# A change to a kernel

A Trainium2 kernel in raw Bass. Each change is traced through the code before it is run; then its result is given, and at the end why.

## The inputs

From the reference program:

~~~python
kernel_name = 'mk_flamingo_gated_d4_seqx_r8_b0d937'
~~~

The reference program's inputs, by name, type and shape:

~~~text
x: float32 [4, 256, 256]
ctx_1024: float32 [4, 256, 128]
g_xattn: float32 [4]
g_ffn: float32 [4]
L0_xattn_in_proj_w: float32 [256, 128]
L0_xattn_conv_w: float32 [256, 4]
L0_xattn_conv_b: float32 [256]
L0_xattn_x_proj_w: float32 [40, 256]
L0_xattn_dt_proj_w: float32 [256, 8]
L0_xattn_dt_proj_b: float32 [256]
L0_xattn_A_log: float32 [256, 16]
L0_xattn_D: float32 [256]
L0_ffn_w_gate: float32 [1024, 256]
L0_ffn_w_up: float32 [1024, 256]
L0_ffn_w_down: float32 [256, 1024]
L1_xattn_Wq: float32 [256, 2048]
L1_xattn_Wk: float32 [128, 2048]
L1_xattn_Wv: float32 [128, 2048]
L1_xattn_Wo: float32 [2048, 256]
L1_xattn_gq: float32 [128]
L1_xattn_gk: float32 [128]
L1_ffn_gate_w: float32 [16, 256]
L1_ffn_expert_gate_up: float32 [16, 352, 256]
L1_ffn_expert_down: float32 [16, 256, 176]
L1_ffn_shared_gate_up: float32 [1408, 256]
L1_ffn_shared_down: float32 [256, 704]
L1_ffn_shared_gate_vec: float32 [1, 256]
L2_xattn_Wq: float32 [128, 128]
L2_xattn_bq: float32 [128]
L2_xattn_Wk: float32 [128, 128]
L2_xattn_bk: float32 [128]
L2_ffn_W1: float32 [1024, 256]
L2_ffn_W2: float32 [256, 1024]
L2_ffn_W3: float32 [1024, 256]
L3_xattn_Wq: float32 [128, 128]
L3_xattn_bq: float32 [128]
L3_xattn_Wk: float32 [128, 128]
L3_xattn_bk: float32 [128]
L3_ffn_gate_weight: float32 [8, 256]
L3_ffn_gate_up_weights: float32 [8, 352, 256]
L3_ffn_down_weights: float32 [8, 256, 176]
L3_ffn_shared_gate_up: float32 [704, 256]
L3_ffn_shared_down: float32 [256, 352]
~~~

## The kernel

This version passes the check below. Parts that the changes do not touch are left out, as marked.

~~~python
def flamingo_kernel(nc, dram, out):
    import concourse.bass as bass
    from concourse import mybir
    from contextlib import ExitStack
    f32, bf16, f32r = mybir.dt.float32, mybir.dt.bfloat16, mybir.dt.float32r
    ALU, ACT = mybir.AluOpType, mybir.ActivationFunctionType
    AX = mybir.AxisListType.X
    P = 128
    DM, TOK, HALF = 256, 1024, 512
    NT, TH = TOK // P, HALF // P
    KC = DM // P
    NS = 16
# ... lines 13 to 18 left out
    NJ = {1: -(-I1 // P), 2: I2 // P, 3: -(-I3 // P)}
    GU, WJ = 2 * KC * P, 2 * KC * P + DM
# ... lines 21 to 27 left out
    def place(region, name, shape, dt=f32):
        size = 2 if dt == bf16 else 4
        for n in shape[1:]:
            size *= n
        size = -(-size // 64) * 64
        t = nc.alloc_sbuf_tensor_at(name, shape, dt, offset=at[region])
# ... lines 34 to 75 left out
    f2w = place("A2", "f2_w", [P, NJ[2], WJ])
# ... lines 77 to 80 left out
    aw = [place(f"AW{l}", f"am_w{n}{l}", [P, P]) for l in (2, 3) for n in "qk"]
# ... lines 82 to 88 left out
    f1b = place("B1", "f1_wb", [P, NJ[1] - J1A, WJ])
# ... lines 90 to 112 left out
    m_xw = place("Bm", "m_x_w", [P, 2, XW])
    m_dtw = place("Bm", "m_dtw", [XW, DM])
    zr, zb = ([place("Bm", f"m_z_{n}{h}", [P, TH]) for h in range(2)] for n in ("scale", "bias"))
    xq = [place("Bf", f"q_x{h}", [P, TH, DM], bf16) for h in range(2)]
    xqa = place("Bf", "q_xa", [P, TH, DM])
    xqT = [place("Bf", f"q_xT{h}", [P, KC, HALF], bf16) for h in range(2)]
    sg0 = [place("Bf", f"q_sg{i}", [P, I0]) for i in range(2)]
    h0 = [place("Bf", f"q_h{i}", [P, I0]) for i in range(2)]
    h0a = [place("Bf", f"q_ha{i}", [P, I0]) for i in range(2)]
    hq = place("Bf", "q_hq", [P, I0], bf16)
    hqT = place("Bf", "q_hqT", [P, I0 // P, P], bf16)
    at["W"] = max(at["B1"], at["B3"], at["Bm"], at["Bf"])
    at["W0"] = at["Wd"] = at["W1"] = at["W2"] = at["W4"] = at["W"]
    w0q = [place("W0", f"w0_quant{i}", [P, KC * I0], bf16) for i in range(3)]
    w_values = place("Wd", "w_abs_values", [P, KC * I0])
    wvT = place("W0", "a1_wvT", [P, HEADS // 2, P])
    sel_bc = place("W0", "sel_bc", [96, 2 * NS, P], bf16)
    wo = place("W0", "a1_wo", [P, HEADS // 2, DM])
    du = [du0, place("W0", "m_du1", [P, 2, HALF])]
    Pm = [place("W1", f"a_P{i}", [P, TH, DM]) for i in range(2)]
    PTh = place("W1", "a_PT_hi", [P, 2, HALF], f32r)
    qh, ql = ([place("W1", f"a_qT_{n}{i}", [P, HALF], f32r) for i in range(2)] for n in ("hi", "lo"))
    kh, kl = (place("W1", f"a_kT_{n}", [P, HALF], f32r) for n in ("hi", "lo"))
    ah, al = (place("W1", f"a_AC_{n}", [P, HALF], f32r) for n in ("hi", "lo"))
    at["qsq"] = at["W1"]
    qsq = place("W1", "a_qsq", [P, HALF])
    xTa = [place("W1", f"a_xT_{n}1", [P, KC, HALF], f32r) for n in ("hi", "lo")]
    rk, rks, rqs, nb, mx, rs, ri = (place("W1", f"a_{n}", [P, TH]) for n in
                                    ("rk", "k_sum", "q_sum", "neg_max", "max", "row_sum", "row_inv"))
    rq = [place("W1", f"a_rq{i}", [P, TH]) for i in range(2)]
    rks0, rk0 = (place("W1", f"a_{n}0", [P, 4 * TH]) for n in ("k_sum", "rk"))
    KB = HEADS2 - TH + 1
    ktok = [place("B1a", f"a_k_tok{i}", [P, TH, 4, P]) for i in range(2)]
    ctkh = place("B1a", "a_ctx_tok_hi", [P, NT, P], f32r)
    PTl = place("B1a", "a_PT_lo", [P, 2, HALF], f32r)
    voh, vol = ([place("B1a", f"a_wvo_{n}{i}", [P, DM], f32r) for i in range(2)] for n in ("hi", "lo"))
    at["B1r"] = at["B1a"]
    at["B1a"] = max(at["B1a"], at["Bf"])
    wkh = place("B1a", "a_wk_hi", [P, HEADS * P], f32r)
    wkl = place("WK", "a_wk_lo", [P, HEADS * P], f32r)
    ch, cl = (place("B1a", f"a_ctxT_{n}", [P, TOK], f32r) for n in ("hi", "lo"))
    AQ = KC * P
    awh, awl = ([place(r, f"a_w_{n}{i}", [P, AQ], f32r) for i, r in enumerate(rs_)] for n, rs_ in (("hi", ("B1a", "B1a")), ("lo", ("B1a", "W1"))))
    assert at["B1a"] <= at["B1"]
    sg = [place("W2", f"f_silu{i}", [P, HALF]) for i in range(2)]
    hh, hl = ([place("W2", f"f_h_{n}{i}", [P, HALF], f32r) for i in range(2)] for n in ("hi", "lo"))
    wgh, wgl = ([place("W2", f"f_wgu_{n}{i}", [P, GU], f32r) for i in range(2)] for n in ("hi", "lo"))
    wdh, wdl = ([place("W2", f"f_wd_{n}{i}", [P, DM], f32r) for i in range(3)] for n in ("hi", "lo"))
    def router_buffers(region, tag):
        return tuple(place(region, f"r_{n}{tag}", shape, dt) for n, shape, dt in
                     (("logits", [P, TH, 24], f32), ("probs", [P, TH, 24], f32),
                      ("replaced", [P, TH, 24], f32), ("top", [P, TH, 8], f32), ("weights", [P, TH, 24], f32), ("columns", [P, 4, TH], f32)))
    routing = router_buffers("W2", "")
    at["W2"] = max(at["W2"], at["qsq"])
    cmbT = place("W2", "r_weights_T", [24, HALF])
    routed_rows = {(l, h): nc.dram_tensor(f"r_rows{l}{h}", (24, HALF), f32, kind="Internal").ap() for l in (1, 3) for h in range(2)}
    xTl1 = place("W2", "x_norm_T1_lo", [P, KC, HALF], f32r)
    first_routing = router_buffers("B1r", "_first")
    assert at["B1r"] <= at["Bf"]
    aP = place("W2", "am_P", [P, DM])
    am = place("W2", "am_cols", [P, 8])
    aqk = [place("W2", f"am_{n}", [P, HALF]) for n in "qk"]
    xTp = [(xTh, xTl), (xTh1, xTl1)]
    SOFTPLUS = [(dA[0], dBu[0], hC[0]), (hst0, dBu[1], hC[1])]
    bc_mid = [Bs[h][0:96, 0:256].bitcast(bf16) for h in range(2)]
    c_gate, c_cw, c_cb, c_dtb, c_al, c_D, c_gq, c_gk, c_b = 0, 8, 16, 18, 20, 52, 54, 55, 56
    stack = ExitStack()
    ps = stack.enter_context(nc.psum_tensor("psum", [P, 8, 512], f32))
    psb = ps[:, :, :].bitcast(bf16)
    sems = {}
    def S(name):
        if name not in sems:
            sems[name] = stack.enter_context(nc.semaphore(name))
        return sems[name]
    LOADS = [
        ("ctxT", ctxT, 0, "ctx"), ("m_in", m_in, 0, "ctx"), ("small", small, 0, "small"),
        ("x", x, 0, "x"), ("m_xw", m_xw, 0, "ssm"), ("m_dtw", m_dtw, 0, "ssm"),
        ("sel_bc", sel_bc, 0, "sel_bc"),
        ("ident", ident, 0, "ident"), ("w0raw", w0raw, 0, "w0"), ("wvT0", wvT, 0, "value"), ("wo0", wo, 0, "value"),
        ("identb", identb, 0, "const"), ("ctk", ctk, 0, "const"), ("had", had, 0, "const"),
# ... lines 193 to 204 stand in the diff
    ORDER = ["M", "F0", "A1", "F"]
    def begin(eng, k):
        if k == 3:
            eng.wait_ge(S("a_out"), HEADS2)
            eng.wait_ge(S("act_step"), 1)
            eng.wait_ge(S("dve_step"), 1)
            eng.wait_ge(S("pool_step"), 1)
    def loaded(eng, *names):
        for n in names:
            group, count = load_count[n]
            eng.wait_ge(S("ld_" + group), count)
    def chain(eng, sem):
        n = [0]
        def link(ins):
            n[0] += 1
            ins.then_inc(S(sem), 1)
            eng.wait_ge(S(sem), n[0])
        return link
    def bc(ap, shape):
        return ap.to_broadcast(shape)
    gate_col = {"M": 0, "F0": 4, "A1": 1, "F1": 5, "A2": 2, "F2": 6, "A3": 3, "F3": 7}
    ln_index = {s: i + 1 for i, s in enumerate([(b, h) for b in ("M", "F0", "A1", "F1") for h in range(2)])}
    for l in (2, 3):
        for h in range(2):
            ln_index[(f"A{l}", h)] = len(ln_index) + 1
            ln_index[(f"F{l}", h)] = len(ln_index) + 1
    G0 = {1: 0, 2: 2 * NJ[1], 3: 2 * (NJ[1] + NJ[2])}
    FT = [(l, h, 2 * (l - 1) + h, j) for l in (1, 2, 3) for h in range(2) for j in range(NJ[l])]
    FN = len(FT)
    FIRST = [G0[l] + h * NJ[l] for l in (1, 2, 3) for h in range(2)] + [FN]
    WEIGHTED = [l == 1 or (l == 3 and j >= J3S) for l, h, q, j in FT]
    ROUTED = [sum(WEIGHTED[:g]) for g in range(FN + 1)]
    beside = {}
    def put(place_, *what):
        beside.setdefault(place_, []).append(what)
    def put_norm(l, h, *places):
        for p, what in zip(places, (("stats", (f"F{l}", h)), ("normalise", (f"F{l}", h)), ("xT", l, h, 0), ("xT", l, h, 1),
                                    ("logits_half", l, h), ("logits", l, h), ("route", l, h), ("route_top", l, h), ("cmbT", l, h))):
            put(p, *what)
    def put_attention(l, h, *places):
        for p, what in zip(places, (("residual", l - 1, h), ("stats", (f"A{l}", h)), ("normalise", (f"A{l}", h)),
                                    ("aT", l, h, 0), ("aT", l, h, 1), ("apply", l, h, 0), ("apply", l, h, 1))):
            put(p, *what)
    def put_map(p, l):
        for s_ in range(14):
            put(p, "map", l, s_)
            if 2 <= s_ % 7 < 6:
                put(p + 1, "map_norm", l, s_)
                p += 2
            p += 2
    P1, P2, P3, P4, P5 = (2 * FIRST[n] for n in range(1, 6))
    put_norm(1, 1, 3, 5, 6, 7, 8, 9, 10, 13, 15)
    put_map(12, 2)
    put_attention(2, 0, P1 + 2, P1 + 4, P1 + 8, P1 + 13, P1 + 15, P1 + 18, P1 + 22)
    for n, p in enumerate((22, 26, 30, 40)):
        put(p, "mix", 2 * n)
    for n, p in enumerate((44, 48, 52, P1, P1 + 6, P1 + 10, P1 + 14, P1 + 19)):
        put(p, "butterfly", n)
    put_norm(2, 0, P1 + 30, P1 + 33, P1 + 35, P1 + 37)
    put_map(P1 + 12, 3)
    put_attention(2, 1, P2 + 2, P2 + 3, P2 + 5, P2 + 6, P2 + 7, P2 + 8, P2 + 9)
    put_norm(2, 1, P2 + 9, P2 + 10, P2 + 12, P2 + 13)
    put(P3 + 2, "router_w", 3)
# ... lines 268 to 274 stand in the diff
    bank7 += [w for p in sorted(beside) for w in beside[p] if w[0] in ("xT", "logits", "cmbT", "map", "mix", "aT", "apply")]
    def owner(l, column):
        if l == 1:
            return min(column // F1, E1)
        return E3 if column < 2 * F3 else min(column // F3 - 2, E3 - 1)
    def pieces(l, j):
        cuts = [p for p in range(P) if p == 0 or owner(l, j * P + p) != owner(l, j * P + p - 1)] + [P]
        return [(a, b, owner(l, j * P + a)) for a, b in zip(cuts, cuts[1:])]
    CW_LOADED = [16 * sum(len(pieces(FT[f][0], FT[f][3])) for f in range(g + 1) if WEIGHTED[f] and ROUTED[f] % 3 == ROUTED[g] % 3)
                 for g in range(FN)]
    CW_AT = [max(g - 2, cmb_at[FT[g][0], FT[g][1]] + 1 if FT[g][:2] != (1, 0) else -1) if WEIGHTED[g] else None for g in range(FN)]
    routed_index = {(1, 0): 0, (1, 1): 1, (3, 0): 2, (3, 1): 3}
    VALUE_AT = [2 * v for v in range(HEADS // 2)] + [NS + 6 + v for v in range(HEADS // 2)]
    def raw_w(l, j):
        if l == 1:
            return f1a[:, j, :] if j < J1A else f1b[:, j - J1A, :]
        return (f2w if l == 2 else f3w)[:, j, :]
    block = stack.enter_context(nc.Block())
# ... lines 293 to 298 stand in the diff
            sp.dma_start(routed_rows[l, h][0:n, :], cmbT[0:n, :]).then_inc(S("cw_stored"), 16)
        for name, dst, step, group in LOADS:
            if step > reached:
                if step == 4:
                    store_rows(1, 1)
                    sp.wait_ge(S("f_wg"), G0[2])
                    sp.wait_ge(S("f_wd"), G0[2])
                    sp.wait_ge(S("f_h"), G0[2])
                elif step == 0.5:
                    sp.wait_ge(S("wvo_copied"), HEADS // 2)
                elif step == 2:
                    sp.wait_ge(S("q_out"), NT)
                else:
                    if step == 3:
# ... lines 313 to 318 stand in the diff
        store_rows(3, 1)
        for h in range(2):
            sp.wait_ge(S("x_final"), h + 1)
            sp.dma_start(out[:, h * TH:(h + 1) * TH, :], x[:, h * TH:(h + 1) * TH, :]).then_inc(S("stored"), 16)
        sp.wait_ge(S("stored"), 32)
    @block.tensor
    def _(pe):
        mm = nc.tensor.matmul
        def transpose_norm(h, s, banks=(2, 3)):
            pe.wait_ge(S("ln_done"), ln_index[s])
            for c in range(KC):
                for t in range(TH):
                    last = nc.tensor.transpose(ps[:, banks[c], t * P:(t + 1) * P], xn[h][:, t, c * P:(c + 1) * P], ident[:, :])
            last.then_inc(S("xT_psum"), 1)
        def mm3(out, wh, wl, xh, xl, start, stop, **kw):
            mm(out, wh, xh, start=start, stop=False, **kw)
            mm(out, wh, xl, start=False, stop=False, **kw)
            return mm(out, wl, xh, start=False, stop=stop, **kw)
        def ssm(k):
            loaded(pe, "ctxT", "m_in")
            for h in range(2):
                for e in range(2):
                    mm(ps[:, 4 * h + e, :], m_in[:, e * P:(e + 1) * P], ctxT[:, h * HALF:(h + 1) * HALF],
                       start=True, stop=True).then_inc(S("m_x"), 1)
            loaded(pe, "m_xw", "m_dtw")
            for h in range(2):
                for e in range(2):
                    pe.wait_ge(S("m_u"), 2 * h + e + 1)
                    last = mm(ps[0:XW, 2 + 4 * h, :], m_xw[:, e, :], u[h][:, e, :], start=e == 0, stop=e == 1)
                last.then_inc(S("m_dbl"), 1)
                pe.wait_ge(S("m_dts"), h + 1)
                for e in range(2):
                    last = mm(ps[:, 4 * h + e, :], m_dtw[96:XW, e * P:(e + 1) * P], dts, start=True, stop=True)
                last.then_inc(S("m_dpre"), 1)
            pe.wait_ge(S("m_bcs"), 2)
            pe.wait_ge(S("m_xs"), 2)
            loaded(pe, "sel_bc", "ident")
            def broadcast_B(g):
                if g:
                    pe.wait_ge(S("m_Bcopy"), g)
                mm(ps[:, 2, :], sel_bc[:, g % NS, :], bcs[g // NS][:, :], start=True, stop=True).then_inc(S("m_B"), 1)
            def output(h):
                pe.wait_ge(S("m_yz"), h + 1)
                for t in range(TH):
                    b, lb = t // 2, t % 2
                    for e in range(2):
                        last = nc.tensor.transpose(ps[:, 4 + t // 2, (t % 2) * DM + e * P:(t % 2) * DM + (e + 1) * P],
                                                   u[h][:, e, b * DM + lb * P:b * DM + (lb + 1) * P], ident[:, :])
                return last
            loaded(pe, "wvT0", "wo0")
            broadcast_B(0)
            broadcast_B(1)
            broadcast_B(2)
            for g in range(2 * NS + 1):
                if g + 3 < 2 * NS:
                    broadcast_B(g + 3)
                if g:
                    pe.wait_ge(S("m_hC"), g)
                if g < 2 * NS:
                    mm(ps[:, 3, :], sel_bc[:, NS + g % NS, :], bcs[g // NS][:, :], start=True, stop=True).then_inc(S("m_C"), 1)
                if g:
                    if g == NS + 1:
                        pe.wait_ge(S("m_y_read"), 1)
                    for e in range(2):
                        last = mm(ps[:, e, :], ident[:, :], hC[(g - 1) % 2][:, e, :], start=(g - 1) % NS == 0, stop=(g - 1) % NS == NS - 1)
                    last.then_inc(S("m_y"), 1)
                if g in VALUE_AT:
                    v = VALUE_AT.index(g)
                    if v == HEADS // 2:
                        loaded(pe, "wvT1", "wo1")
                        pe.wait_ge(S("m_res"), 1)
                    if v >= 2:
                        pe.wait_ge(S("wvo_copied"), v - 1)
                    if v == 3:
                        pe.wait_ge(S("w_scales"), 1)
                    mm(ps[:, 4 + v % 2, 0:DM], wvT[:, v % (HEADS // 2), :], wo[:, v % (HEADS // 2), :], start=True, stop=True).then_inc(S("wvo_psum"), 1)
                if g == 5:
                    pe.wait_ge(S("wvo_copied"), 2)
                    pe.wait_ge(S("wabs_part"), 1)
                    pe.wait_ge(S("ones_set"), 1)
# ... lines 399 to 487 left out
        def gate_up(g):
# ... lines 489 to 497 left out
            if g >= 2:
                pe.wait_ge(S("f_sg"), g - 1)
                pe.wait_ge(S("f_m"), g - 1)
# ... lines 501 to 641 left out
        def side(place_):
            for w in beside.get(place_, ()):
# ... lines 644 to 653 left out
                elif kind == "logits_half":
# ... lines 655 to 657 left out
                    continue
# ... lines 659 to 663 left out
                elif kind == "map":
# ... lines 665 to 667 left out
                    if s_ < 2:
                        loaded(pe, "am3k")
                        last = mm(ps[:, 7, :], aw[2 * (l - 2) + s_][:, :], ctxT[:, b * HALF:(b + 1) * HALF], start=True, stop=True)
# ... lines 671 to 678 left out
                elif kind == "mix":
                    j = w[1]
                    use_bank7(w)
                    loaded(pe, "had", "f2w")
                    mm(ps[:, 7, 0:DM], had[:, :], f2w[:, j, GU:WJ], start=True, stop=True)
                    last = mm(ps[:, 7, DM:2 * DM], had[:, :], f2w[:, j + 1, GU:WJ], start=True, stop=True)
# ... lines 685 to 691 left out
                else:
                    continue
                last.then_inc(S("b7_put"), 1)
        def ffns(k):
# ... lines 696 to 706 left out
            for g in range(FN + 2):
                if 2 <= g < FN:
# ... lines 709 to 724 left out
    def _(act):
# ... lines 726 to 734 left out
        def norm_T(n, banks, dst):
            act.wait_ge(S("xT_psum"), n)
            for c in range(KC):
                last = copy(dst[:, c, :], ps[:, banks[c], :])
# ... lines 739 to 904 left out
        def gu_hi(g):
            l, h, q, j = FT[g]
            if j == 0:
                loaded(act, {1: "f1a", 2: "f2w", 3: "f3w"}[l])
            if l == 1 and j == J1A:
                loaded(act, "f1b")
# ... lines 911 to 928 left out
        def silu(g):
            act.wait_ge(S("f_gate"), g + 1)
            if g >= 2:
                act.wait_ge(S("f_m"), g - 1)
# ... lines 933 to 1025 left out
        def side(place_):
            for w in beside.get(place_, ()):
# ... lines 1028 to 1041 left out
                elif kind == "map":
# ... lines 1043 to 1051 left out
        def ffns(k):
            def rows_hi(g):
                if not WEIGHTED[g]:
                    act.wait_ge(S("f_m"), g + 1)
# ... lines 1056 to 1060 left out
            for g in range(FN + 1):
                if g:
                    rows_hi(g - 1)
                if 0 < g < FN:
                    silu(g)
                side(2 * g)
                for f in range(max(g, 3), min(g + 3, FN)):
                    if CW_AT[f] == g:
                        routing_rows(f)
                if g + 2 < FN:
                    gu_hi(g + 2)
                if g + 1 < FN:
# ... lines 1073 to 1084 left out
    def _(dve):
# ... lines 1086 to 1101 left out
        def normalise(h, dst):
            normalise_rows(h, dst, 0, TH)
        def normalise_rows(h, dst, t0, n):
            dve.wait_ge(S("ln_rstd"), n_tail[0])
            for t in range(t0, t0 + n):
                last = V.tensor_scalar(dst[:, t, :], x[:, h * TH + t, :], mv[:, t, 0:1], rstd[:, t:t + 1],
# ... lines 1108 to 1127 left out
        def ssm(k):
# ... lines 1129 to 1135 left out
            def conv(h, e):
                dve.wait_ge(S("m_x"), 2 * h + e + 1)
                dst, src = (a.rearrange("p (b l) -> p b l", b=2) for a in (dlt[h][:, e, :], ps[:, 4 * h + e, :]))
                c = c_cw + 4 * e
                link(V.tensor_scalar(dst, src, small[:, c + 3:c + 4], None, ALU.mult))
                for s_ in range(1, 4):
                    last = V.scalar_tensor_tensor(dst[:, :, s_:DM], src[:, :, 0:DM - s_], small[:, c + 3 - s_:c + 4 - s_], dst[:, :, s_:DM],
# ... lines 1143 to 1351 left out
        def silu_up(g):
            dve.wait_ge(S("f_up"), g + 1)
            dve.wait_ge(S("f_sg"), g + 1)
            V.tensor_tensor(ps[:, 2 + 2 * (g % 2), :], sg[g % 2][:, :], ps[:, 3 + 2 * (g % 2), :], ALU.mult).then_inc(S("f_m"), 1)
# ... lines 1356 to 1457 left out
        def side(place_):
            for w in beside.get(place_, ()):
# ... lines 1460 to 1463 left out
                    residual(f"F{l}", h)
                    V.tensor_copy(scratch[:, 12:13], epsc[:, :]).then_inc(S("x_added"), 1)
                elif kind == "stats":
                    stats(w[1][1])
                elif kind == "normalise":
                    normalise(w[1][1], xn[1])
                elif kind == "xT":
                    _, l, h, c = w
                    n = bank7.index(w)
                    dve.wait_ge(S("f_xT_hi"), sum(1 for v in bank7[:n + 1] if v[0] == "xT"))
                    V.tensor_tensor(xTp[h][1][:, c, :], ps[:, 7, :], xTp[h][0][:, c, :].bitcast(f32),
                                    ALU.subtract).then_inc(S("b7_free"), 1)
                elif kind == "apply":
                    _, l, h, b = w
                    bank7_put(w)
                    xv = x[:, h * TH + 2 * b:h * TH + 2 * b + 2, :].rearrange("p t d -> p (t d)")
                    c = gate_col[f"A{l}"]
                    V.scalar_tensor_tensor(xv, ps[:, 7, :], tg[:, c:c + 1], xv, ALU.mult, ALU.add).then_inc(S("b7_free"), 1)
                    dve.wait_ge(S("b7_free"), bank7.index(w) + 1)
                elif kind == "logits":
                    bank7_put(w)
                    take_logits(w[1], w[2])
                elif kind == "route":
                    router(w[1], w[2])
                elif kind == "route_top":
                    router_top(w[1], w[2])
                elif kind == "cmbT":
                    bank7_put(w)
                    n = (E1 if w[1] == 1 else E3) + 1
                    dve.wait_ge(S("cw_stored"), 16 * routed_index[w[1:]])
                    V.tensor_copy(cmbT[0:n, :], ps[0:n, 7, :]).then_inc(S("b7_free"), 1)
                elif kind == "map" and w[2] % 7 >= 2:
                    _, l, s_ = w
                    b, s_ = s_ // 7, s_ % 7
                    n = 8 * (l - 2) + 4 * b + s_ - 1
                    bank7_put(w)
                    if s_ < 6:
                        V.tensor_reduce(am[:, 0:1], ps[:, 7, 0:DM], AX, ALU.max).then_inc(S("am_max"), 1)
                    if s_ > 2:
                        t = s_ - 3
                        last = V.tensor_copy(attT[l][:, :, b, t * P:(t + 1) * P], ps[:, 7, DM:2 * DM].rearrange("p (c m) -> p c m", c=KC))
                        if s_ == 6:
                            last.then_inc(S("b7_free"), 1)
                            continue
                        link(last)
                    dve.wait_ge(S("am_max"), n)
                    V.tensor_scalar(am[:, 1:2], am[:, 0:1], -1.0, None, ALU.mult).then_inc(S("am_nb"), 1)
                elif kind == "map_norm":
                    _, l, s_ = w
                    n = 8 * (l - 2) + 4 * (s_ // 7) + s_ % 7 - 1
                    dve.wait_ge(S("am_exp"), n)
                    link(V.reciprocal(am[:, 3:4], am[:, 2:3]))
                    V.tensor_scalar(aP[:, :], aP[:, :], am[:, 3:4], None, ALU.mult).then_inc(S("am_pn"), 1)
                    dve.wait_ge(S("am_pn"), n)
                    V.tensor_copy(scratch[:, 13:14], epsc[:, :]).then_inc(S("b7_free"), 1)
                elif kind == "mix":
                    j = w[1]
                    bank7_put(w)
                    link(V.tensor_copy(wmix[:, 0:2, :], ps[:, 7, :].rearrange("p (a d) -> p a d", a=2)))
                    V.tensor_tensor(f2w[:, j, GU:WJ], wmix[:, 0, :], wmix[:, 1, :], ALU.add)
                    V.tensor_tensor(f2w[:, j + 1, GU:WJ], wmix[:, 0, :], wmix[:, 1, :], ALU.subtract).then_inc(S("b7_free"), 1)
                    dve.wait_ge(S("b7_free"), bank7.index(w) + 1)
                elif kind == "butterfly":
                    n = w[1]
                    st, b = (2, n + n // 2 * 2) if n < 4 else (4, n - 4)
                    lo_, hi_ = f2w[:, b, GU:WJ], f2w[:, b + st, GU:WJ]
                    link(V.tensor_tensor(wmix[:, 0, :], lo_, hi_, ALU.subtract))
                    link(V.tensor_tensor(lo_, lo_, hi_, ALU.add))
                    V.tensor_copy(hi_, wmix[:, 0, :]).then_inc(S("w2_mixed"), 1)
                    dve.wait_ge(S("w2_mixed"), n + 1)
        def ffns(k):
            def weighted(g):
                gate = ps[:, 2 + 2 * (g % 2), :]
                dve.wait_ge(S("f_m"), g + 1)
                dve.wait_ge(S(f"cw_loaded{ROUTED[g] % 3}"), CW_LOADED[g])
                V.tensor_tensor(gate, gate, cw[FT[g][0]][ROUTED[g] % 3][:, :], ALU.mult).then_inc(S("f_h"), 1)
            def rows_lo(g):
                dve.wait_ge(S("f_hh"), g + 1)
                if g >= 2:
                    dve.wait_ge(S("f_down"), g - 1)
# ... lines 1544 to 1554 stand in the diff
                    V.tensor_copy(scratch[:, 8:9], epsc[:, :]).then_inc(S("dve_step"), 1)
                side(2 * g)
                side(2 * g + 1)
                for q, h in ((5, 0),):
                    if 2 * g + 1 == 2 * FIRST[q] + 3:
                        V.tensor_copy(scratch[:, 10 + h:11 + h], epsc[:, :]).then_inc(S("x_final"), 1)
            dve.wait_ge(S("f_down"), FN)
            residual("F3", 1)
            V.tensor_copy(scratch[:, 11:12], epsc[:, :]).then_inc(S("x_final"), 1)
        for k, s in enumerate(ORDER):
            if s == "A1":
                attn1(k, last_output)
            elif s == "M":
                ssm(k)
            elif s == "F":
                ffns(k)
            else:
                last_output = ffn0(k)
    @block.gpsimd
    def _(pool):
        G = nc.gpsimd
        n_rstd = [0]
        def rstd_of():
            n_rstd[0] += 1
            pool.wait_ge(S("ln_var"), n_rstd[0])
            G.tensor_tensor(rstd[:, :], ve[:, :], mhalf[:, :], ALU.pow).then_inc(S("ln_rstd"), 1)
        def parts(i):
            pool.wait_ge(S("a_wh"), i + 1)
            G.tensor_tensor(awl[i % 2][:, :].rearrange("p (c n) -> p c n", c=KC), wq[:, :, (i % HEADS) * P:(i % HEADS + 1) * P],
                            awh[i % 2][:, :].bitcast(f32).rearrange("p (c n) -> p c n", c=KC), ALU.subtract).then_inc(S("a_w"), 1)
        def context_lo(h):
            sl = slice(h * HALF, (h + 1) * HALF)
            pool.wait_ge(S("a_ch"), 1)
            G.tensor_tensor(cl[:, sl], ctxT[:, sl], ch[:, sl].bitcast(f32), ALU.subtract).then_inc(S("a_ctx"), 1)
        def key_weights_lo(n):
            sl = slice(n * HALF, (n + 1) * HALF)
            pool.wait_ge(S("a_wkh"), n + 1)
            G.tensor_tensor(wkl[:, sl], wk[:, sl], wkh[:, sl].bitcast(f32), ALU.subtract).then_inc(S("a_wk"), 1)
        def value_parts(i):
            pool.wait_ge(S("a_voh"), i + 1)
            G.tensor_tensor(vol[i % 2][:, :], wvo[:, i % HEADS, :], voh[i % 2][:, :].bitcast(f32), ALU.subtract).then_inc(S("a_vol"), 1)
        def norms(i):
            pool.wait_ge(S("a_rks"), i + 1)
            if i:
                pool.wait_ge(S("a_ktok"), i)
            r, s_ = (rk0, rks0) if i == 0 else (rk, rks)
            G.tensor_scalar(r[:, :], s_[:, :], 1.0 / P, EPS, ALU.mult, ALU.add).then_inc(S("a_rk_var"), 1)
            pool.wait_ge(S("a_rk_var"), i + 1)
            G.tensor_tensor(r[:, :], r[:, :], mhalf[:, :] if i else bc(mhalf[:, 0:1], [P, 4 * TH]), ALU.pow).then_inc(S("a_rk"), 1)
        def norm_q(i):
            pool.wait_ge(S("a_rqs"), i + 1)
            if i > 1:
                pool.wait_ge(S("a_exp"), i - 1)
            G.tensor_scalar(rq[i % 2][:, :], rqs[:, :], 1.0 / P, EPS, ALU.mult, ALU.add).then_inc(S("a_rq_var"), 1)
            pool.wait_ge(S("a_rq_var"), i + 1)
            G.tensor_tensor(rq[i % 2][:, :], rq[i % 2][:, :], mhalf[:, :], ALU.pow).then_inc(S("a_rq"), 1)
        def gu_lo(g):
            l, h, q, j = FT[g]
            pool.wait_ge(S("f_wgh"), g + 1)
            G.tensor_tensor(wgl[g % 2][:, :], raw_w(l, j)[:, 0:GU], wgh[g % 2][:, :].bitcast(f32), ALU.subtract).then_inc(S("f_wg"), 1)
        def d_lo(g):
            l, h, q, j = FT[g]
            pool.wait_ge(S("f_wdh"), g + 1)
            if g == 1:
                pool.wait_ge(S("a_out"), HEADS2)
            G.tensor_tensor(wdl[g % 3][:, :], raw_w(l, j)[:, GU:WJ], wdh[g % 3][:, :].bitcast(f32), ALU.subtract).then_inc(S("f_wd"), 1)
        def router_lo(l):
            pool.wait_ge(S("r_wh"), 1 if l == 1 else 2)
            G.tensor_tensor(wrl[:, :, :], fr[l][:, :, :], wrh[:, :, :].bitcast(f32), ALU.subtract).then_inc(S("r_w"), 1)
        def side(place_):
            for w in beside.get(place_, ()):
                if w[0] == "stats":
                    rstd_of()
                elif w[0] == "router_w":
                    router_lo(3)
        pool.wait_ge(S("mhalf_set"), 1)
        rstd_of()
        rstd_of()
        for k, s in enumerate(ORDER):
            if s == "F0":
# ... lines 1635 to 1645 left out
                continue
            if s == "A1":
# ... lines 1648 to 1670 left out
                continue
            if s == "F":
                gu_lo(1)
                d_lo(0)
                for g in range(FN):
                    side(2 * g)
                    if g + 2 < FN:
                        gu_lo(g + 2)
                    if g + 1 < FN:
                        d_lo(g + 1)
                    side(2 * g + 1)
                continue
# ... lines 1683 to 1693 left out
def kernel(**inputs):
# ... lines 1695 to 1699 left out
    f = {k: np.asarray(v) for k, v in inputs.items()}
    P = 128
    def rows(w):
        return w.reshape(-1, P, w.shape[1]).transpose(1, 0, 2)
    def pad_rows(w):
        n = -(-w.shape[0] // P) * P
        return np.concatenate([w, np.zeros((n - w.shape[0], w.shape[1]), w.dtype)])
# ... lines 1707 to 1725 left out
    while had.shape[0] < P:
# ... lines 1727 to 1729 left out
    def tiles(gate, up, down):
        n = -(-gate.shape[0] // P)
# ... lines 1732 to 1734 left out
    def experts_and_shared(gu, shared_gu, down, shared_down, shared_first):
        w, ws = gu.shape[1] // 2, shared_gu.shape[0] // 2
# ... lines 1737 to 1739 left out
    def router(w):
        return rows(np.concatenate([w, np.zeros((32 - w.shape[0], 256), w.dtype)]).T)
# ... lines 1742 to 1744 left out
    arrays = {
# ... lines 1746 to 1755 left out
        "f1a": f1w[:, :10], "f1b": f1w[:, 10:],
        "f1r": router(np.concatenate([f["L1_ffn_gate_w"], f["L1_ffn_shared_gate_vec"]])),
        "am2q": f["L2_xattn_Wq"].T, "am2k": f["L2_xattn_Wk"].T, "am3q": f["L3_xattn_Wq"].T, "am3k": f["L3_xattn_Wk"].T,
        "f2w": tiles(f["L2_ffn_W1"], f["L2_ffn_W3"], f["L2_ffn_W2"].T),
# ... lines 1760 to 1763 left out
    dram, given = {}, {}
    for name, a in arrays.items():
        a = np.ascontiguousarray(a)
        given["in_" + name] = a
        t = nc.dram_tensor("in_" + name, a.shape, mybir.dt.from_np(a.dtype), kind="ExternalInput").ap()
        dram[name] = t
    out = nc.dram_tensor("out_x", (P, 8, 256), mybir.dt.float32, kind="ExternalOutput").ap()
    flamingo_kernel(nc, dram, out)
    r = run_bass_kernel_spmd(nc, [given], core_ids=[0])
    return np.asarray(r.results[0]["out_x"]).transpose(1, 0, 2).reshape(4, 256, 256)
~~~

## The check

Each version is built for the chip and then run in the instruction-level simulator with its race detector on. The run must end, and the outputs must be finite and agree with the reference within bounds. A version can fail by a data race, a semaphore race, a deadlock, NaN or inf, wrong values, a read of memory that it has not written, or a refusal by the build. The simulator fills memory that was never written with NaN and refuses most reads of bytes that still belong to an earlier tile. The race detector takes semaphore waits and drains, with what follows from them, as order. Queue order serves between TensorE's matmuls and transposes, except in the row-tile case below; on another engine it does not order a compute instruction's write after an earlier compute instruction's read, whatever the distance. It also counts as data races, when nothing orders them, two engines on one PSUM bank and 32-partition quadrant, reads included; two matmuls from different row tiles of one tiling mode into one bank and quadrant; and two Pool instructions in which different Q7 cores both read or both write the same 16 partitions, the cores being counted from each operand's start partition. A wait on an engine's compute instruction covers its earlier compute instructions. Most reads of SBUF or PSUM bytes last written under another tensor's name are refused, padding included.

## Change 1, to the kernel above

~~~diff
--- before.py
+++ after.py
@@ -193,12 +193,15 @@
         ("wk", wk, 0, "qk"), ("wq", wq, 0, "qk"),
         ("wvT1", wvT, 0.5, "value"), ("wo1", wo, 0.5, "value"),
         ("f1r", fr[1], 2, "route"), ("f1a", f1a, 2, "f1a"),
-        ("f1b", f1b, 3, "f1b"), ("am2q", aw[0], 3, "map"), ("am2k", aw[1], 3, "map"), ("f2w", f2w, 3, "f2"),
+        ("am2q", aw[0], 3, "map"), ("am2k", aw[1], 3, "map"), ("f1b", f1b, 3, "f1b"), ("f2w", f2w, 3, "f2"),
         ("am3q", aw[2], 3, "map"), ("am3k", aw[3], 3, "map"),
         ("f3r", fr[3], 4, "route"), ("f3w", f3w, 4, "f3"),
     ]
     load_count = {name: (group, 16 * sum(1 for _, _, s2, g2 in LOADS if g2 == group and s2 <= step))
                   for name, _, step, group in LOADS}
+    PIECES = {"f1b": 6, "f2w": 2}
+    for name, pieces_of in PIECES.items():
+        load_count[name] = (load_count[name][0], 16 * pieces_of)
     SPLIT_AT = NT - 4
     KEY_BANKS = (4, 2, 3, 7)
     AC_BANK = [4] * (HEADS2 - 1) + [6]
@@ -268,7 +271,7 @@
     put_attention(3, 0, P3 + 2, P3 + 3, P3 + 5, P3 + 6, P3 + 7, P3 + 8, P3 + 9)
     put_norm(3, 0, P3 + 9, P3 + 10, P3 + 12, P3 + 13, P3 + 14, P3 + 15, P4, P4 + 1, P4 + 2)
     put_attention(3, 1, P4 + 2, P4 + 5, P4 + 7, P4 + 9, P4 + 11, P4 + 13, P4 + 15)
-    put_norm(3, 1, P4 + 17, P4 + 19, P4 + 20, P4 + 22, P4 + 23, P4 + 24, P4 + 26, P5, P5 + 1)
+    put_norm(3, 1, P4 + 17, P4 + 19, P4 + 20, P4 + 22, P4 + 23, P4 + 24, P4 + 25, P4 + 27, P5 + 1)
     put(P5 + 3, "residual", 3, 0)
     cmb_at = {w[1:]: p // 2 for p in beside for w in beside[p] if w[0] == "cmbT"}
     bank7 = [("xT", 1, 0, 0), ("xT", 1, 0, 1), ("logits", 1, 0), ("cmbT", 1, 0)]
@@ -293,6 +296,7 @@
     @block.sync
     def _(sp):
         reached = 0
+        paced = 0
         def store_rows(l, h):
             n = (E1 if l == 1 else E3) + 1
             sp.wait_ge(S("b7_free"), bank7.index(("cmbT", l, h)) + 1)
@@ -313,6 +317,13 @@
                         store_rows(1, 0)
                     begin(sp, step)
                 reached = step
+            if name in PIECES:
+                n = -(-dst.shape[1] // PIECES[name])
+                for a in range(0, dst.shape[1], n):
+                    paced += 1
+                    sp.wait_ge(S("f_m"), paced)
+                    sp.dma_start(dst[:, a:a + n, :], dram[name][:, a:a + n, :]).then_inc(S("ld_" + group), 16)
+                continue
             full = tuple(slice(None) for _ in dst.shape)
             sp.dma_start(dst[full], dram[name]).then_inc(S("ld_" + group), 16)
         store_rows(3, 0)
@@ -1544,11 +1555,11 @@
                 V.tensor_tensor(hl[g % 2][:, :], ps[:, 2 + 2 * (g % 2), :], hh[g % 2][:, :].bitcast(f32), ALU.subtract).then_inc(S("f_hl"), 1)
             for g in range(FN + 1):
                 if g:
-                    if WEIGHTED[g - 1]:
-                        weighted(g - 1)
                     rows_lo(g - 1)
                 if 0 < g < FN:
                     silu_up(g)
+                if g < FN and WEIGHTED[g]:
+                    weighted(g)
                 if g == 1:
                     dve.wait_ge(S("a_out"), HEADS2)
                     residual("A1", 1)
~~~

### Trace

1. The hunks in order.
 - LOADS: `am2q` and `am2k` move ahead of `f1b`. `am3q` and `am3k` stay behind `f2w`. `PIECES` sets the counts of `f1b` to 96 and `f2w` to 32.
 - put_norm(3, 1): the last places become P4+25, P4+27 and P5+1.
 - SP: new counter `paced`.
 - SP: `f1b` and `f2w` go out in pieces, each behind `f_m >= paced`.
 - DVE ffns: `weighted(g)` runs after `silu_up(g)` instead of one trip later, touching PSUM bank 2+2*(g%2), `cw` slots and semaphore `f_h`.

2. Piece counts. `f1b` is `[P, NJ[1] - J1A, WJ]` with 10 tiles in `f1a`; NJ[1] is not printed. The code makes ceil(X/n) pieces with n = ceil(X/6), X being the tile count. X = 17 gives n = 3, starts 0, 3, 6, 9, 12, 15, so 6 pieces and 96. X = 13 to 15 would give 5 pieces and 80 against a wait for 96. X cannot be fixed from the printed lines; the loop never makes more than 6. For `f2w`, mix uses tiles 0 to 7 and the butterflies pair them, so NJ[2] is 8: n = 4, starts 0 and 4, 2 pieces, count 32.

3. Values waited for. With 6 pieces in `f1b`, its waits are f_m >= 1 to 6, and those of `f2w` are f_m >= 7 and 8. The only printed increment of `f_m` is in `silu_up(g)`, giving g+1. So f_m = 8 needs `silu_up(7)`, which waits `f_up >= 8` and `f_sg >= 8`.

4. Does the user of `f1b` close a cycle? ACT calls `gu_hi(g + 2)` in trip g, so `gu_hi(10)` falls in trip 8 and waits ld_f1b >= 96. The sixth piece needs f_m 6, from `silu_up(5)`, whose gate `silu(5)` precedes trip 8 on ACT. With 6 pieces this closes. The first mix is at place 22, trip 11, and needs f_m 8 from trip 7; taken alone, that also closes.

5. What do the loads behind `f2w` wait for? SP issues in program order and its `wait_ge` precedes each piece, so `am3q` and `am3k` are not issued until f_m is 8. Their group is "map", shared with `am2q` and `am2k`. All four have step 3, so each name's load_count is 16 * 4 = 64. Moving `am2q` and `am2k` forward brings that group only to 32.

6. Who waits for 64? `put_map(12, 2)` places ("map", 2, 0) at place 12 and ("map", 2, 1) at 14. PE for s_ < 2 executes `loaded(pe, "am3k")` before `mm(ps[:, 7, :], aw[...], ctxT[...])`. So even the layer 2 map, which reads only `aw[0]` and `aw[1]`, needs ld_map >= 64. PE therefore stops at place 12 until f_m has reached 8.

7. Can f_m reach 8 while PE stands there? Where PE calls `side` against `gate_up` is among the left-out lines, so `gate_up(7)` may or may not already be issued. Suppose it is; then `f_up >= 8` can be met and the question moves to `f_sg >= 8`, which is ACT's `silu(7)`.

8. ACT trip 6 runs `rows_hi(5)`, `silu(6)`, then `side(12)`. Trip 7 comes later and holds `silu(7)`. Does ACT wait in side(12)? The DVE branch is `kind == "map" and w[2] % 7 >= 2`, so DVE leaves s_ 0 and 1 alone. PE cannot read PSUM, and by the Trainium skill's PSUM page GpSimd and DMA cannot reach it either. The product in bank 7 therefore has to be taken by ACT, whose side has an `elif kind == "map":` branch. Its body is left out, but it must wait for PE's `b7_put` of this very item, since it reads that item's result into `aqk`.

9. The chain by hand:
 - PE at ("map", 2, 0) waits ld_map >= 64.
 - SP, having issued `am2q`, `am2k`, the `f1b` pieces and the first `f2w` piece, waits f_m >= 8 and has ld_map at 32.
 - DVE has run `silu_up(6)`, so f_m is 7; place 12 holds no DVE map work. It goes on to trip 7 and `silu_up(7)` waits f_sg >= 8.
 - ACT has f_sg at 7 and stands in `side(12)` waiting for PE's matmul in bank 7.
 PE waits for SP, SP for DVE, DVE for ACT, and ACT for PE. If PE's side(12) comes before `gate_up(7)`, the cycle is shorter: DVE also lacks `f_up` 8.

10. Does another piece count escape it? With 5 pieces in `f1b` the second `f2w` piece needs f_m 7, which `silu_up(6)` gives, and this cycle opens. But then ld_f1b ends at 80 while `gu_hi(10)` waits for 96, which never comes. Fewer pieces are no better. Every possible count therefore stops.

11. The early multiplication. `weighted(g)` waits `f_m >= g+1`, so `silu_up(g)` has landed in the bank before it is multiplied. It waits `cw_loaded` at CW_LOADED[g]. `routing_rows` for f = 27, in case NJ[1] is 27, is due at trip 25 on ACT, ahead of trip 27. `rows_lo(g)` then comes a trip later on the same DVE queue behind `f_hh`. Rows_hi for weighted tiles is partly left out. No cycle shows here among printed waits.

12. put_norm(3, 1). `logits`, `route`, `route_top` and `cmbT` keep ascending places, with `cmbT` at P5+1 as before, so `cmb_at` is unchanged. `bank7` is derived from the sorted places. Nothing printed is upset.

13. Destination safety of the pieces. `begin(sp, 3)` still runs before `am2q`, the first step 3 load, so `f1b` and `f2w` are written only after the same waits plus `f_m`. No new overwrite arises.

14. Weighing. The cycle of step 9 is met in trips 6 and 7 on every schedule, because each member is a program-order wait. One unseen link is ACT's map body, forced by which engine can drain bank 7. The alternative of step 10 also hangs. No race or bad value is found ahead of it. The forecast is a deadlock: the paced `f2w` holds back `am3q` and `am3k`, which PE needs at place 12.

Verdict before the run: it deadlocks (chance of passing: 4 in 100).

### Result

The version deadlocked.

~~~text
DeadlockException: Deadlock detected!
simulate(): machine quiescent with 22 timeline(s) still parked — deadlock:
  core 0 I-11268: parked on SemWait { wait: SyncWait { sync_type: semaphore, id: 240, ant_name: Some("f_hh"), wait_mode: sem_ge_imm, wait_value: Some(7), wait_reg: None }, receive_overhead_ns: 11 }
  core 0 I-13260: parked on SemWait { wait: SyncWait { sync_type: semaphore, id: 235, ant_name: Some("f_wgh"), wait_mode: sem_ge_imm, wait_value: Some(9), wait_reg: None }, receive_overhead_ns: 35 }
  core 0 I-278: parked on SemWait { wait: SyncWait { sync_type: semaphore, id: 121, ant_name: Some("f_m"), wait_mode: sem_ge_imm, wait_value: Some(8), wait_reg: None }, receive_overhead_ns: 0 }
[cut]
~~~

## Trying a fix

Steps 5 to 9 found this: `am3q` and `am3k` sit behind SP's `f_m` 8 wait, which the message shows. `f_wgh` 9 is Pool's `gu_lo(8)`, so ACT is short of `gu_hi(8)` in trip 6; `f_hh` 7 is DVE's `rows_lo(6)`, ahead of `silu_up(7)`.

~~~diff
--- before.py
+++ after.py
@@ -194,6 +194,7 @@
         ("wvT1", wvT, 0.5, "value"), ("wo1", wo, 0.5, "value"),
         ("f1r", fr[1], 2, "route"), ("f1a", f1a, 2, "f1a"),
-        ("am2q", aw[0], 3, "map"), ("am2k", aw[1], 3, "map"), ("f1b", f1b, 3, "f1b"), ("f2w", f2w, 3, "f2"),
+        ("am2q", aw[0], 3, "map"), ("am2k", aw[1], 3, "map"),
         ("am3q", aw[2], 3, "map"), ("am3k", aw[3], 3, "map"),
+        ("f1b", f1b, 3, "f1b"), ("f2w", f2w, 3, "f2"),
         ("f3r", fr[3], 4, "route"), ("f3w", f3w, 4, "f3"),
     ]
~~~

All four map loads now go out after `begin(sp, 3)` and before any `f_m` wait, so the count of 64 no longer depends on trip 7. The first mix, in trip 11, and `gu_hi(10)`, in trip 8, need only earlier `f_m` values. Counts and destinations stay as they were. The risk left is a fault hidden behind the stop: the piece count of `f1b`, or a left-out wait that leaned on the later `weighted`. Both look sound. Chance of passing: 85 in 100.

The patched version passed the check.

The run confirms that moving the two loads ends the stop, and that nothing hidden behind it fails the check; the patched version was not run on a chip. The patch cures the fault and keeps all pacing of `f1b` and `f2w`; the layer 3 map weights merely go out ahead of them. Another place to mend is PE's `loaded(pe, "am3k")`, with a group per layer (not run). The `put_norm` and `weighted` hunks were not tested alone.

## Why change 1 failed

A paced load holds back every later load of its queue, so nothing that the pacing engines need first may stand behind it. That follows from SP's program order and from `load_count`, which here counts the shared group "map" whole, since all four of its loads have step 3. Before the change the same loads also stood behind `f2w`, but no step 3 load waited for `f_m`.

The semaphore waits in the code can never be met, and the Trainium skill's page on debugging hangs names unsatisfiable semaphore waits as a cause of hangs, so a chip would hang too (not run).

The trace in hindsight. The forecast was right. Steps 5, 6 and 9 decided it. Step 9 is false where DVE "goes on to trip 7 and `silu_up(7)` waits f_sg >= 8": trip 7 runs `rows_lo(6)` first, and the message shows `f_hh` >= 7. The ring is unchanged, since ACT, whose `rows_hi(6)` also belongs to trip 7, owes that increment too (the increment itself is in left-out lines). For the same reason the last sentence of step 9 is false: even if PE's side(12) comes before `gate_up(7)`, DVE does not reach its wait for `f_up` 8, and the cycle still runs through ACT.

The wait for 8 on `f_m` settles the doubt of steps 2 and 10: `f1b` makes six pieces. Pool's park on `f_wgh` >= 9 fits step 8, which inferred ACT's left-out map body. Step 7 rested on PE's left-out order, but the ring through `f_hh` holds whichever way PE orders them. The pass of the patched version bears out steps 4 and 11 to 13, which found no other stop or race.

To carry over. When loads on one queue are paced by a progress semaphore, check every load queued behind them, and every wait that counts a whole shared group, against the progress the pacing demands. Here a layer 2 item needed the layer 3 weights' increments.
